# A change to a kernel

A Trainium2 kernel in raw Bass. Each change is traced through the code before it is run; then its result is given, and at the end why.

## The inputs

From the reference program:

~~~python
kernel_name = 'mk_audio_tower_d2_tok_audfeat512_r4_c8bde2'
~~~

The reference program's inputs, by name, type and shape:

~~~text
x: float32 [16, 750, 64]
L0_tok_W: float32 [128, 320]
L0_tok_b: float32 [128]
L0_tok_gamma: float32 [128]
L0_tok_beta: float32 [128]
L0_attn_Wg: float32 [384, 128]
L0_attn_bg: float32 [384]
L0_attn_Wlr: float32 [1, 128]
L0_attn_blr: float32 [1]
L0_attn_Wo: float32 [128, 128]
L0_attn_bo: float32 [128]
L0_ffn_gate_weight: float32 [128, 16]
L0_ffn_w1: float32 [16, 128, 128]
L0_ffn_b1: float32 [16, 128]
L0_ffn_w2: float32 [16, 128, 128]
L0_ffn_b2: float32 [16, 128]
L1_attn_video_embeds: float32 [64, 12, 128]
L1_attn_ln1_g: float32 [128]
L1_attn_ln1_b: float32 [128]
L1_attn_Wq: float32 [128, 128]
L1_attn_bq: float32 [128]
L1_attn_Wk: float32 [128, 128]
L1_attn_bk: float32 [128]
L1_attn_Wv: float32 [128, 128]
L1_attn_bv: float32 [128]
L1_attn_Wo: float32 [128, 128]
L1_attn_bo: float32 [128]
L1_attn_Wl: float32 [128, 128]
L1_attn_bl: float32 [128]
L1_attn_ln2_g: float32 [128]
L1_attn_ln2_b: float32 [128]
L1_attn_ln3_g: float32 [128]
L1_attn_ln3_b: float32 [128]
L1_ffn_gate_w: float32 [128, 8]
L1_ffn_gate_b: float32 [8]
L1_ffn_w1: float32 [8, 128, 256]
L1_ffn_b1: float32 [8, 256]
L1_ffn_w2: float32 [8, 256, 128]
L1_ffn_b2: float32 [8, 128]
~~~

## The kernel

This version passes the check below. Parts that the changes do not touch are left out, as marked.

~~~python
from contextlib import ExitStack
import numpy as np
import concourse.bass as bass
from concourse import mybir
ALU = mybir.AluOpType
ACT = mybir.ActivationFunctionType
F32 = mybir.dt.float32
BF16 = mybir.dt.bfloat16
AX_X = mybir.AxisListType.X
P = 128
B = 16
T_IN = 750
CTX = 5
T = T_IN - CTX + 1
C = 128
NC = 6
LAST = T - (NC - 1) * P
TP = NC * P
NCH = B * NC
PAIRS = B // 2
HALF_T = T // 2
EVEN = ((0, HALF_T + 1), (HALF_T + 1, HALF_T - 1))
GC = 3
GW = GC * P
# ... lines 25 to 29 left out
E1 = 8
NV = 64
FR = 12
NFREE = (384, T - 384)
EPS = 1e-5
def rows(c):
    return P if c < NC - 1 else LAST
class Ctx:
    pass
def phase_scope(nc, k):
# ... lines 40 to 42 left out
    def sb(name, shape, dt=F32):
        return stack.enter_context(nc.sbuf_tensor(name, shape, dt))
    def sem(name):
        taken.append(stack.enter_context(nc.semaphore(name)))
        return taken[-1]
# ... lines 48 to 52 left out
def conv_phase(nc, k):
    stack, sb, sem = phase_scope(nc, k)
    with stack:
# ... lines 56 to 58 left out
        RING = 3
        xh, xl = sb("c_xh", [P, RING, T_IN], F32R), sb("c_xl", [P, RING, T_IN], F32R)
# ... lines 61 to 68 left out
        conv_ps, conv_relu, stats = sem("conv_ps"), sem("conv_relu"), sem("conv_stats")
# ... lines 70 to 74 left out
        with nc.Block() as block:
# ... lines 76 to 124 left out
            def _(act):
# ... lines 126 to 139 left out
                for b in range(B):
                    if b + 2 < B:
                        high(b + 2)
                    for half in range(2):
                        act.wait_ge(conv_ps, 2 * b + half + 1)
                        at, wide = EVEN[half]
                        nc.scalar.activation(yT[:, b, at:at + wide], k.ps[:, b % 2 * 2 + half, 0:wide], ACT.Relu,
                                             bias=k.conv_b[:, 0:1]).then_inc(conv_relu, 1)
# ... lines 148 to 185 left out
        with nc.Block() as block:
# ... lines 187 to 190 left out
            def _(pool):
                for b in range(B):
                    pool.wait_ge(tr_ps, b + 1)
                    nc.gpsimd.tensor_scalar(yn[:, b % 2, 0:T], yT[:, b, :], bsc[:, 2:3], bsc[:, 3:4],
                                            ALU.mult, ALU.add).then_inc(yn_ready, 1)
            @block.vector
            def _(dve):
                def stats(b):
# ... lines 199 to 205 left out
                dve.wait_ge(counted, B)
            @block.tensor
            def _(pe):
                pe.sem_inc(tr_ps, 2)
# ... lines 210 to 219 left out
            def _(act):
                act.sem_inc(h_stored, 2)
                act.wait_ge(pads, 1)
                with act.Fori(0, PAIRS) as i:
                    for par in range(2):
# ... lines 225 to 229 left out
                        nc.scalar.activation(k.h[0:LAST, b, NC - 1, :],
                                             k.psf[0:LAST, o + 5 * P:o + 6 * P], ACT.Copy).then_inc(h_stored, 1)
def norm_phase(nc, k, tag, twice=False, shift=False):
    stack, sb, sem = phase_scope(nc, k)
    with stack:
# ... lines 235 to 239 left out
        with nc.Block() as block:
# ... lines 241 to 273 left out
            def _(act):
                act.wait_ge(chain, chain0 + 7)
                nc.scalar.activation(tmp[:, 2, :], tmp[:, 1, :], ACT.Sqrt, bias=k.eps[:, 0:1]).then_inc(rooted, 1)
                if twice:
                    act.wait_ge(chain, chain0 + 10)
                    nc.scalar.activation(tmp[:, 2, :], tmp[:, 3, :], ACT.Sqrt, bias=k.eps[:, 0:1]).then_inc(rooted, 1)
def over_pairs(eng, body):
# ... lines 281 to 286 stand in the diff
        self.xl = sb(tag + "xl", [P, 4, GC, P])
        self.xT = sb(tag + "xT", [P, 2, TP])
        self.normed, self.turned, self.moved = sem(tag + "normed"), sem(tag + "turned"), sem(tag + "moved")
    def norm(self, i, g, src):
        for j in range(GC):
            c = (g % 2) * GC + j
            at = i * (2 * NC) + ((g // 2) * NC + c)
# ... lines 294 to 313 left out
    def move(self, act, i, g, bank, scale=None, bias=None):
# ... lines 315 to 324 left out
def delta_phase(nc, k):
    stack, sb, sem = phase_scope(nc, k)
    with stack:
        BS = 16
        BIG = 2 * BS
# ... lines 330 to 332 left out
        xl = sb("d_xl", [P, 4, GC, P])
        yb = sb("yb", [P, 4, GC, P])
        xT = sb("d_xT", [P, 2, 2, TP])
# ... lines 336 to 379 left out
        def bc(row, n, w=P):
            return row[:, None, :].to_broadcast([P, n, w])
        def seq(t, par):
            return t[:, par * NC:(par + 1) * NC]
# ... lines 384 to 394 left out
        with nc.Block() as block:
            @block.vector
            def _(dve):
                def norm(i, g):
                    for j in range(GC):
                        c = (g % 2) * GC + j
                        at = i * (2 * NC) + ((g // 2) * NC + c)
# ... lines 402 to 469 left out
                def stats(i, par):
                    dve.wait_ge(h_ready, i * 4 + (2 * par + 2 + 4))
                    for c in range(NC):
                        at = i * (2 * NC) + (par * NC + c)
# ... lines 474 to 478 left out
                def body(i, p, before_last, last_pair):
                    q = 1 - p
                    more = not (before_last or last_pair)
                    for c in range(NC):
                        for par in range(2):
                            if c:
                                dve.wait_ge(r_ps, i * UP + ((c - 1) * 2 + par + 1))
                                nc.vector.tensor_tensor(R[:, par, :], kvl[:, p, par * NC + c, C:2 * C],
                                                        k.ps[:, par * 4, 0:P], ALU.subtract).then_inc(r_ready, 1)
                        for par in range(2):
                            dve.wait_ge(u_ps, i * 12 + (c * 2 + par + 1))
                            nc.vector.tensor_scalar(UU[:, par, P:2 * P], k.ps[:, par * 4, 0:P],
                                                    kvl[:, p, par * NC + c, 2 * C:2 * C + 1], None, ALU.mult)
                            nc.vector.tensor_copy(UU[:, par, 0:P], k.ps[:, par * 4, 0:P]).then_inc(u_ready, 1)
                        if c == 1 and not last_pair:
                            for par in range(2):
                                gram(i + 1, par)
                        if c in (3, 4) and more:
                            for g in (2 * c - 6, 2 * c - 5):
                                dve.wait_ge(turned, i * 4 + (g + 5))
                                norm(i + 2, g)
                    for par in range(2):
                        dve.wait_ge(m_ps, i * 2 + (par + 1))
                        nc.vector.tensor_tensor(bb[:, par, :], k.ps[:, par * 4, 0:P], k.bo0[:, :],
                                                ALU.add).then_inc(bb_ready, 1)
                    dve.wait_ge(bb_ready, i * 2 + 2)
                    for g in range(4):
                        par = g // 2
                        dve.wait_ge(y_ps, i * 4 + (g + 1))
                        dve.wait_ge(h_ready, i * 4 + (g + 1))
                        nc.vector.tensor_tensor(yb[:, g], k.ps[:, par * 4 + g % 2, 0:GW].rearrange("p (c t) -> p c t", t=P),
                                                bc(bb[:, par, :], GC), ALU.add).then_inc(yb_ready, 1)
                    if more:
                        part(i + 2, p, range(12))
                    if not last_pair:
                        levels(i + 1, False, p if more else None)
# ... lines 515 to 532 left out
            def _(pool):
# ... lines 534 to 545 left out
                def added(i):
# ... lines 547 to 559 left out
            def _(sp):
# ... lines 561 to 564 left out
                for i in range(PAIRS - 2):
# ... lines 566 to 568 left out
                    for b in range(P // BIG):
                        at = slice(b * BIG, (b + 1) * BIG)
# ... lines 571 to 584 left out
                    for b in range(P // BIG):
                        at = slice(b * BIG, (b + 1) * BIG)
                        sp.dma_start(D[at, :, at], k.blocks[1, b].rearrange("m j i -> j m i")).then_inc(db_out, 16)
            @block.scalar
            def _(act):
# ... lines 590 to 617 left out
                def body(i, p, before_last, last_pair):
                    q = 1 - p
                    for c in range(NC):
                        if c == 0 and not last_pair:
                            keys(i + 1, q)
                        for par in range(2):
                            act.wait_ge(sk_ps, i * 12 + (c * 2 + par + 1))
                            if c < NC - 1:
                                nc.scalar.activation(S[:, par, :], k.ps[:, par * 4 + 1, 0:P], ACT.Copy).then_inc(s_ready, 1)
                            else:
                                nc.scalar.activation(kvs[:, par, :], k.ps[:, par * 4 + 1, P:2 * P],
                                                     ACT.Copy).then_inc(kvs_ready, 1)
                        if c == 0 and not last_pair:
                            for par in range(2):
                                unit(par)
                    for par in range(2):
                        act.wait_ge(pt_ps, i * 2 + (par + 1))
                        nc.scalar.activation(PT[:, par, :], k.ps[:, par * 4, 0:P + 1], ACT.Copy).then_inc(pt_ready, 1)
                    for par in range(2):
                        act.wait_ge(m_ps, i * 2 + (par + 1))
                        nc.scalar.activation(M[:, par, :], k.ps[:, par * 4 + 1, 0:P], ACT.Copy).then_inc(m_ready, 1)
                    if not (before_last or last_pair):
                        keys_in(i + 2, p)
                    if not last_pair:
                        levels(i + 1)
# ... lines 643 to 654 left out
            def _(pe):
                def front(i, q, kind, x):
# ... lines 657 to 731 left out
                def body(i, p, before_last, last_pair):
# ... lines 733 to 790 left out
class ExpertOrder:
    TILES = 2 * E0 * CAP // P
    BATCHES = 6
    LEAD = 4
# ... lines 795 to 817 left out
    def parts(self, tile):
# ... lines 819 to 829 left out
    def front(self):
# ... lines 831 to 840 left out
    def units(self):
        out = []
        pieces, front = self.pieces(), self.front()
        N = len(pieces)
        ends = [lo + tile * P < E0 * CAP * (par + 1) == hi + tile * P for tile, par, lo, hi in pieces]
        parts = [2.5 if ends[(m + self.LEAD) % N] else 1 for m in range(N)]
        shares = [int(len(front) * sum(parts[:m]) / sum(parts)) for m in range(N)] + [len(front)]
        for at in range(self.LEAD - N, PAIRS * N):
# ... lines 849 to 872 left out
def expert_choice_phase(nc, k):
    stack, sb, sem = phase_scope(nc, k)
    with stack:
        F32R = mybir.dt.float32r
        HB = B // 2
        order = ExpertOrder()
        units = order.units()
        TILES = order.TILES
        HT = TILES * PAIRS // 2
# ... lines 882 to 905 left out
        gates = sb("gates", [P, 2 * HT])
# ... lines 907 to 912 left out
        lg_ps, lg_free, chain, expd = (sem(x) for x in ("lg_ps", "lg_free", "sm_chain", "sm_exp"))
# ... lines 914 to 918 left out
        t_ps, t_moved, hid_ps, hid_ready, o_ps, o_ready = (
# ... lines 920 to 933 left out
        with nc.Block() as block:
# ... lines 935 to 958 left out
            def _(dve):
                for i in range(HP):
                    for g in range(4):
# ... lines 962 to 964 left out
                        for j in range(GC):
                            at = chunk(i, g, j)
# ... lines 967 to 1013 left out
                for p, kind, x in units:
# ... lines 1015 to 1034 left out
                    elif kind == "added":
# ... lines 1036 to 1039 left out
                        if s == 0:
                            hh = k.h[:, b, 0:GC, :]
                            nc.vector.tensor_tensor(hh, hh, bank, ALU.add).then_inc(h_added, 1)
                        else:
                            hh = k.h[:, b, GC:NC - 1, :]
                            nc.vector.tensor_tensor(hh, hh, bank[:, 0:GC - 1, :], ALU.add)
                            hh = k.h[0:LAST, b, NC - 1, :]
# ... lines 1047 to 1080 left out
            def _(act):
                def normed(i, g):
                    act.wait_ge(nt.turned, (i - 1) * 4 + (g + 1))
                    act.wait_ge(kept[g], i * 16 * (1 + g % 2))
                    for j in range(GC):
                        at = chunk(i, g, j)
                        last = nc.scalar.activation(nt.xl[:, g, j, :], k.h[:, at // NC, at % NC, :], ACT.Identity,
                                                    bias=k.mean[:, at:at + 1], scale=k.rstd[:, at:at + 1])
                    last.then_inc(nt.normed, 1)
                def logits(i):
# ... lines 1091 to 1094 left out
                def exponent(hf):
                    act.wait_ge(chain, 5 * hf + 2)
                    part = z[:, hf * HCH:(hf + 1) * HCH, :]
                    nc.scalar.activation(part, part, ACT.Exp).then_inc(expd, 1)
# ... lines 1099 to 1272 left out
def video_phase(nc, k):
    stack, sb, sem = phase_scope(nc, k)
    with stack:
# ... lines 1276 to 1282 left out
        stats, rooted, chain, normed = sem("v_stats"), sem("v_root"), sem("v_chain"), sem("v_normed")
        vt_ps, vt_ready, k_ps, v_ps, laid, vd_ready = (
            sem(x) for x in ("vt_ps", "vt_ready", "vk_ps", "vv_ps", "v_laid", "vd_ready"))
        with nc.Block() as block:
# ... lines 1287 to 1318 left out
            def _(act):
# ... lines 1320 to 1322 left out
                nc.scalar.activation(vT[:, :], k.psf[:, 0:NC * P], ACT.Identity, scale=k.g1[:, 0:1],
                                     bias=k.b1n[:, 0:1]).then_inc(vt_ready, 1)
# ... lines 1325 to 1340 left out
def attention_phase(nc, k):
    stack, sb, sem = phase_scope(nc, k)
    with stack:
# ... lines 1344 to 1357 left out
        tree, summed, rd_ready, w_ready, a_ps, a_ready, o_ps, o_ready = (
            sem(x) for x in ("tree", "summed", "rd_ready", "aw_ready", "a_ps", "a_ready", "ao_ps", "ao_ready"))
        logged = sem("logged")
        ST = 2 * NC
# ... lines 1362 to 1379 left out
        with nc.Block() as block:
# ... lines 1381 to 1417 left out
            def _(act):
                def norm(i, g):
                    for j in range(GC):
                        c = (g % 2) * GC + j
                        at = i * ST + (g // 2) * NC + c
# ... lines 1423 to 1471 left out
            def _(pool):
                for n in range(NCH):
                    e, m = eb[:, n % 4], wide(n)
                    if n >= 2:
                        pool.wait_ge(summed, n - 1)
                    for s in range(3):
                        pool.wait_ge(e_ready, 3 * n + s + 1)
                        v = s * FB
                        nc.gpsimd.tensor_tensor(t1[:, n % 2, 0:m, 2 * s:2 * s + 2].rearrange("p t v -> p v t"),
                                                e[:, v:v + 2, 0:m], e[:, v + 2:v + 4, 0:m], ALU.add).then_inc(tree, 1)
            @block.tensor
            def _(pe):
# ... lines 1484 to 1492 left out
                for n in range(NCH + 5):
                    a = n - 4
                    logits, values = n < NCH, 0 <= a < NCH
# ... lines 1496 to 1536 left out
                    if 0 <= o < NCH:
# ... lines 1538 to 1540 left out
                        elif before:
                            pe.wait_ge(q_ready, before[0] * 4 + before[1] + 1)
                        elif o:
                            pe.wait_ge(o_ready, o)
                        nc.tensor.matmul(k.ps[:, 7, 0:P], ones[:, :], bo3[:, :], start=True, stop=False)
                        nc.tensor.matmul(k.ps[:, 7, 0:P], aT[:, o % 2, :], k.wo1[:, :],
                                         start=False, stop=True).then_inc(o_ps, 1)
# ... lines 1548 to 1554 stand in the diff
    def pair(self, last_pair):
        out = []
# ... lines 1557 to 1575 stand in the diff
    def bank(self, n):
        return (n + len(self.PROLOGUE)) % 4
    def vectors(self, pieces):
        return sum(kind in self.BY_VECTOR for kind, _, _ in pieces)
    def filled(self, i, n):
        return i * len(self.steady) + (len(self.PROLOGUE) + n + 1)
    def emptied(self, i, n, by_vector, last_pair=False):
        pieces = self.PROLOGUE + self.of(last_pair)[:n + 1]
        v, steady_v = self.vectors(pieces), self.vectors(self.steady)
        if by_vector:
            return i * steady_v + v
        return i * (len(self.steady) - steady_v) + (len(pieces) - v)
    def find(self, kind, x, par, last_pair=False):
        return next(n for n, (k, y, u) in enumerate(self.of(last_pair)) if (k, y) == (kind, x) and u // E1 == par)
def tail_phase(nc, k):
    stack, sb, sem = phase_scope(nc, k)
    with stack:
        F32R = mybir.dt.float32r
        order = TailOrder()
        PRO = len(order.PROLOGUE)
# ... lines 1596 to 1604 stand in the diff
        wl1 = sb("t_wl1", [P, C])
        stats = sb("t_stats", [P, 3, NC, 6])
        nv = sb("t_nv", [P, 4, NC])
        mean, rstd = sb("t_mean", [P, 3, NC]), sb("t_rstd", [P, 3, NC])
        lg, l2, pr, oh0, oh1 = (sb("t_" + x, [P, NC, E1]) for x in ("lg", "l2", "pr", "oh0", "oh1"))
        mx, pm = sb("t_mx", [P, 2, NC]), sb("t_pm", [P, NC])
        wt = sb("t_wt", [P, 2, P])
        minus_half = sb("t_minus_half", [P, NC])
        wT = sb("t_wT", [NC * E1, P])
        full, free, freed, o_ps, added = (sem(x) for x in ("t_full", "t_free", "t_freed", "t_o_ps", "t_added"))
        w_split, wl_ready, normed_o, normed_x = (sem(x) for x in ("t_w_split", "t_wl", "t_normed_o", "t_normed_x"))
# ... lines 1616 to 1621 stand in the diff
        b2 = k.b2_1[:].rearrange("p c d -> p (c d)")
        def bc(row):
            return row[:, None, :].to_broadcast([P, GC, P])
        def seq(i, q):
            return i * 2 + q
        def nth(i, q, each, n):
            return i * (2 * each) + (q * each + n)
# ... lines 1629 to 1632 left out
        def filled(i, kind, x, q):
            return order.filled(i, piece(kind, x, q))
        def emptied(i, kind, x, q):
            n = piece(kind, x, q)
            if n < 0:
                done = order.PROLOGUE[:n + PRO + 1]
                v = order.vectors(done)
                return v if kind in order.BY_VECTOR else len(done) - v
            return order.emptied(i, n, kind in order.BY_VECTOR)
        def group(ap):
            return ap.rearrange("p (c t) -> p c t", t=P)
        def bank_of(kind, x, q):
            return order.bank(piece(kind, x, q))
        with nc.Block() as block:
# ... lines 1647 to 1657 stand in the diff
                def norm_out(i, q):
                    for c in range(NC):
                        last = nc.vector.bn_stats(stats[:, 2, c, :], k.big[:, seq(i, q), c, :])
                    last.then_inc(small, 1)
# ... lines 1662 to 1667 left out
                def linear_sum(i, q):
                    for g in range(2):
                        dve.wait_ge(full, filled(i, "lin", g, q))
                        nc.vector.tensor_tensor(ol[:, g * GC:(g + 1) * GC, :],
                                                group(k.ps[:, bank_of("lin", g, q), 0:GW]), bc(k.bl), ALU.add).then_inc(freed, 1)
                    dve.wait_ge(freed, emptied(i, "lin", 1, q))
                    for c in range(NC):
                        last = nc.vector.bn_stats(stats[:, 0, c, :], ol[:, c, :])
                    last.then_inc(small, 1)
                def variance(i, q, w, n):
                    me, ve, mo, vo = (stats[:, w, :, x] for x in (1, 2, 4, 5))
                    dve.wait_ge(small, nth(i, q, SMALL, n))
                    nc.vector.tensor_tensor(nv[:, 0, :], me, mo, ALU.add)
                    nc.vector.tensor_tensor(nv[:, 1, :], me, mo, ALU.subtract)
                    nc.vector.tensor_tensor(nv[:, 2, :], ve, vo, ALU.add).then_inc(small, 1)
                    dve.wait_ge(small, nth(i, q, SMALL, n + 1))
                    nc.vector.tensor_scalar(mean[:, w, :], nv[:, 0, :], 0.5, None, ALU.mult)
                    nc.vector.tensor_tensor(nv[:, 3, :], nv[:, 1, :], nv[:, 1, :], ALU.mult)
                    nc.vector.tensor_scalar(nv[:, 2, :], nv[:, 2, :], 1.0 / C, EPS, ALU.mult, ALU.add).then_inc(small, 1)
                    dve.wait_ge(small, nth(i, q, SMALL, n + 2))
                    nc.vector.scalar_tensor_tensor(out=nv[:, 1, :], in0=nv[:, 3, :], scalar=0.25,
                                                   in1=nv[:, 2, :], op0=ALU.mult, op1=ALU.add).then_inc(varied, 1)
                    dve.wait_ge(rooted, nth(i, q, 3, ROOT[w]))
                def norm_sum(i, q):
# ... lines 1692 to 1694 left out
                    dve.wait_ge(small, nth(i, q, SMALL, 7))
                    for c in range(NC):
                        last = nc.vector.tensor_scalar(ol[:, c, :], ol[:, c, :], rstd[:, 0, c:c + 1],
                                                       mean[:, 0, c:c + 1], ALU.mult, ALU.add)
                        if c % GC == GC - 1:
                            last.then_inc(timed, 1)
# ... lines 1701 to 1715 stand in the diff
                            last.then_inc(normed_x, 1)
                prio = k.prio[:, None, :].to_broadcast([P, NC, E1])
                def wide(a):
                    return a[:, :, None].to_broadcast([P, NC, E1])
                def rank(i, q):
                    n = [0]
                    def link(ins):
                        n[0] += 1
                        ins.then_inc(ranked, 1)
                        dve.wait_ge(ranked, nth(i, q, RANKS, n[0]))
                    dve.wait_ge(full, filled(i, "logits", 0, q))
                    nc.vector.tensor_tensor(lg[:], k.ps[:, bank_of("logits", 0, q), 0:NC * E1].rearrange("p (c e) -> p c e", e=E1),
                                            k.gate_b[:, None, :].to_broadcast([P, NC, E1]), ALU.add).then_inc(freed, 1)
                    dve.wait_ge(freed, emptied(i, "logits", 0, q))
# ... lines 1730 to 1740 left out
                def weigh(i, q):
                    n = [RANKED]
                    def link(ins):
                        n[0] += 1
                        ins.then_inc(ranked, 1)
                        dve.wait_ge(ranked, nth(i, q, RANKS, n[0]))
                    dve.wait_ge(expd, nth(i, q, 1, 1))
                    dve.wait_ge(ranked, nth(i, q, RANKS, RANKED))
                    link(nc.vector.tensor_scalar(pm[:], mx[:, 0, :], 1.0, None, ALU.add))
                    link(nc.vector.reciprocal(mx[:, 1, :], pm[:]))
                    link(nc.vector.tensor_tensor(mx[:, 0, :], mx[:, 0, :], mx[:, 1, :], ALU.mult))
                    link(nc.vector.tensor_tensor(l2[:], oh1[:], wide(mx[:, 0, :]), ALU.mult))
                    link(nc.vector.tensor_tensor(pr[:], oh0[:], wide(mx[:, 1, :]), ALU.mult))
                    link(nc.vector.tensor_tensor(wt[:, q % 2, 0:NC * E1].rearrange("p (c e) -> p c e", e=E1), l2[:], pr[:],
# ... lines 1755 to 1761 stand in the diff
                        dve.wait_ge(full, order.filled(i, n))
                        nc.vector.tensor_tensor(hh, hh, group(k.ps[:, order.bank(n), 0:GW]), ALU.add).then_inc(freed, 1)
# ... lines 1764 to 1791 stand in the diff
                            norm_tokens(i, par + 1)
                        if e == 6 and not last_pair:
                            norm_out(i, par + 2)
                        if e == 7 and front:
                            rank(i, par + 1)
                        if u:
# ... lines 1798 to 1803 stand in the diff
                linear_sum(0, 0)
                norm_sum(0, 0)
# ... lines 1806 to 1813 stand in the diff
                    pool.wait_ge(varied, nth(i, q, 3, ROOT[w]))
                    nc.gpsimd.tensor_tensor(rstd[:, w, :], nv[:, 1, :], minus_half[:], ALU.pow).then_inc(rooted, 1)
                def front(i, q, first=False):
                    if first:
                        pool.wait_ge(w_split, 1)
                        pool.wait_ge(normed_o, 2)
                        nc.gpsimd.tensor_tensor(w1l[:], k.w1_1[:], w1h[:].bitcast(F32), ALU.subtract).then_inc(w_split, 1)
                    root(i, q, 0)
                    for g in range(2):
                        t = ol[:, g * GC:(g + 1) * GC, :]
                        pool.wait_ge(timed, nth(i, q, 2, g + 1))
                        nc.gpsimd.tensor_tensor(t, t, bc(k.g3), ALU.mult).then_inc(scaled, 1)
                        pool.wait_ge(scaled, nth(i, q, 4, 2 * g + 1))
                        nc.gpsimd.tensor_tensor(t, t, bc(k.b3n), ALU.add).then_inc(scaled, 1)
                    root(i, q, 1)
# ... lines 1829 to 1835 stand in the diff
                        root(i, 2, 2)
                        front(i, 2)
                        root(i, 3, 2)
                nc.gpsimd.memset(wt[:], 0.0).then_inc(zeroed, 1)
# ... lines 1840 to 1844 left out
                over_pairs(pool, body)
            @block.scalar
            def _(act):
                def empty(i, q, kind, x, bank):
                    if kind == "turn_o":
                        nc.scalar.activation(oT[x], k.ps[:, bank, 0:GW], ACT.Identity, scale=k.g2c[:, 0:1],
# ... lines 1851 to 1857 stand in the diff
                def body(i, last_pair):
                    for n, (kind, x, u) in enumerate(order.of(last_pair)):
                        if kind in order.BY_VECTOR:
# ... lines 1861 to 1866 stand in the diff
                        if x == 0:
                            act.wait_ge(o_ps, i * U + (u + 1))
# ... lines 1869 to 1883 stand in the diff
                def room(i, n, last_pair):
                    if n >= 4:
                        by_vector = order.of(last_pair)[n - 4][0] in order.BY_VECTOR
# ... lines 1887 to 1893 stand in the diff
                        for j in range(GC):
                            last = nc.tensor.transpose(k.ps[:, bank, j * P:(j + 1) * P], ol[:, x * GC + j, :], k.ident[:, :])
                    elif kind == "lin":
                        pe.wait_ge(free, emptied(i, "turn_o", x, q))
# ... lines 1898 to 1900 left out
                    elif kind == "turn_x":
                        pe.wait_ge(normed_x, nth(i, q, 2, x + 1))
                        for j in range(GC):
                            last = nc.tensor.transpose(k.ps[:, bank, j * P:(j + 1) * P], xl[:, x, j, :], k.ident[:, :])
                    elif kind == "logits":
# ... lines 1906 to 1912 stand in the diff
                    e = u % E1
# ... lines 1914 to 1927 stand in the diff
                        bank = order.bank(n)
                        room(i, n, last_pair)
                        if kind == "hidden":
                            f, s = divmod(x, 2)
                            g, w = par * 2 + s, NFREE[s]
                            if e == 0 and f == 0:
                                pe.wait_ge(split, nth(i, par, 2, s + 1))
                            ps = k.ps[:, bank, 0:w]
                            nc.tensor.matmul(ps, w1h[:, 2 * e + f, :], xh[:, g, 0:w], start=True, stop=False)
                            nc.tensor.matmul(ps, w1h[:, 2 * e + f, :], xlo[:, g, 0:w], start=False, stop=False)
                            nc.tensor.matmul(ps, w1l[:, 2 * e + f, :], xh[:, g, 0:w],
                                             start=False, stop=True).then_inc(full, 1)
                        elif kind == "wT":
                            pe.wait_ge(ranked, nth(i, par, RANKS, RANKS))
                            nc.tensor.transpose(k.ps[:, bank, 0:P], wt[:, par, :], k.ident[:, :]).then_inc(full, 1)
                        elif kind == "bias":
# ... lines 1944 to 1949 stand in the diff
                            if u:
                                output(i, u - 1, last_pair)
                    output(i, U - 1, last_pair)
                pe.sem_inc(o_ps, 2)
                pe.wait_ge(wl_ready, 1)
                for n, (kind, x, _) in enumerate(order.PROLOGUE):
                    if n >= 4:
                        prior = order.PROLOGUE[n - 4]
# ... lines 1958 to 1964 stand in the diff
        def sb(name, shape, dt=F32):
            return ctx.enter_context(nc.sbuf_tensor(name, shape, dt))
        k.out = out
        k.xT = a["xT"]
        k.ps = ctx.enter_context(nc.psum_tensor("banks", [P, 8, 512], F32))[:]
        k.psf = k.ps.rearrange("p b n -> p (b n)")
# ... lines 1971 to 1978 left out
        k.norm_chain, k.norm_rooted = (
            ctx.enter_context(nc.semaphore(x)) for x in ("norm_chain", "norm_rooted"))
        k.norm_past = (0, 0)
        k.stale = []
        first, rest = [], []
        def load(name, shape, dram, group=rest, dt=F32):
# ... lines 1985 to 1992 left out
        def col(name, src, group=rest):
            return load(name, [P, 1], a[src].rearrange("(p a) -> p a", a=1), group)
        def row(name, src, lo=0, n=C):
# ... lines 1996 to 1999 left out
        k.ident = load("ident", [P, P], a["ident"], first)
# ... lines 2001 to 2022 left out
        k.video = load("video", [P, NC, C], a["video"].rearrange("(c p) d -> p c d", p=P))
# ... lines 2024 to 2043 left out
        k.w1_1 = load("w1_1", [P, 2 * E1, P], a["L1_ffn_w1T"])
        k.w2_1 = load("w2_1", [P, 2 * E1, C], a["L1_ffn_w2"].rearrange("e (f p) d -> p (e f) d", p=P))
        k.b1_1 = load("b1_1", [P, 2 * E1], a["L1_ffn_b1T"])
        block_diagonal = [(k.b2_1[c * E1:(c + 1) * E1, c, :], a["L1_ffn_b2"]) for c in range(NC)]
        k.first_loads, k.rest_loads = first, rest
        k.zeroed_loads = block_diagonal + [(k.gate0[:, 0:E0], a["L0_ffn_gate_weight"])]
# ... lines 2050 to 2055 stand in the diff
        delta_phase(nc, k)
        norm_phase(nc, k, "n1", shift=True)
        expert_choice_phase(nc, k)
        norm_phase(nc, k, "n2", twice=True, shift=True)
        with ExitStack() as att:
            k.big = att.enter_context(nc.sbuf_tensor("o_all", [P, B, NC, C], F32))
# ... lines 2062 to 2118 left out
~~~

## The check

Each version is built for the chip and then run in the instruction-level simulator with its race detector on. The run must end, and the outputs must be finite and agree with the reference within bounds. A version can fail by a data race, a semaphore race, a deadlock, NaN or inf, wrong values, a read of memory that it has not written, or a refusal by the build. The simulator fills memory that was never written with NaN and refuses most reads of bytes that still belong to an earlier tile.

## Change 1, to the kernel above

~~~diff
--- before.py
+++ after.py
@@ -281,6 +281,11 @@
     with eng.Fori(0, PAIRS - 1) as i:
         body(i, False)
     body(PAIRS - 1, True)
+def first_then_pairs(eng, body):
+    body(0, False, True)
+    with eng.Fori(1, PAIRS - 1) as i:
+        body(i, False, False)
+    body(PAIRS - 1, True, False)
 class NormTranspose:
     def __init__(self, nc, k, tag, sb, sem):
         self.nc, self.k = nc, k
@@ -1548,7 +1553,7 @@
 class TailOrder:
     PROLOGUE = [("turn_o", 0, 0), ("turn_o", 1, 0), ("lin", 0, 0), ("lin", 1, 0), ("turn_x", 0, 0), ("turn_x", 1, 0),
                 ("logits", 0, 0)]
-    BY_VECTOR = ("lin", "logits", "bias")
+    BY_VECTOR = ("lin", "logits", "bias", "back")
     def __init__(self):
         self.steady, self.ending = self.pair(False), self.pair(True)
         assert len(self.steady) % 4 == 0
@@ -1557,19 +1562,22 @@
         for u in range(2 * E1):
             par, e = divmod(u, E1)
             front = not (last_pair and par)
-            out += [("hidden", x, u) for x in range(4)]
+            out += [("hidden", x, u) for x in range(2)]
+            if e == 0:
+                out.append(("wT", 0, u))
+            if e == 7 and front:
+                out.append(("logits", 0, u))
+            out += [("hidden", x, u) for x in range(2, 4)]
             if e == 0 and front:
                 out += [("turn_o", g, u) for g in range(2)]
             if e == 1 and front:
                 out += [("lin", g, u) for g in range(2)]
             if e == 2:
-                out.append(("wT", 0, u))
+                out += [("back", g, u) for g in range(2)]
             if e == 3:
                 out += [("bias", g, u) for g in range(2)]
             if e in (5, 6) and front:
                 out.append(("turn_x", e - 5, u))
-            if e == 7 and front:
-                out.append(("logits", 0, u))
         return out
     def of(self, last_pair):
         return self.ending if last_pair else self.steady
@@ -1596,9 +1604,11 @@
         w1h, w1l = sb("t_w1h", [P, 2 * E1, P], F32R), sb("t_w1l", [P, 2 * E1, P], F32R)
         xh, xlo = sb("t_xh", [P, 4, GW], F32R), sb("t_xlo", [P, 4, GW], F32R)
         xl = sb("t_xl", [P, 2, GC, P])
-        xT = sb("t_xT", [P, 4, GW])
+        xT = sb("t_xT", [P, 2, GW])
         ol = sb("t_ol", [P, NC, P])
-        hx = sb("t_hx", [P, NC, P])
+        wtb = sb("t_wtb", [P, 2, NC, P])
+        sums = sb("t_sums", [P, 2, TP])
+        parts = k.video[:].rearrange("p c d -> p (c d)")
         room = [t[:].rearrange("p e f -> p (e f)") for t in (k.w1_0, k.w2_0)]
         gb = [r[:, 0:2 * TP].rearrange("p (f t) -> p f t", f=2) for r in room]
         oT = [r[:, 2 * TP:2 * TP + GW] for r in room]
@@ -1616,6 +1626,9 @@
         small, varied, rooted, timed, scaled, summed, split = (
             sem(x) for x in ("t_small", "t_varied", "t_rooted", "t_timed", "t_scaled", "t_summed", "t_split"))
         ranked, expd, zeroed, halved = sem("t_ranked"), sem("t_expd"), sem("t_zeroed"), sem("t_halved")
+        gates_out, gates_in = sem("t_gates_out"), [sem(f"t_gates_in{q}") for q in range(2)]
+        folded, final = sem("t_folded"), sem("t_final")
+        MORE = E1 - 1
         U = 2 * E1
         SMALL, RANKS, RANKED = 10, 18, 12
         ROOT = (2, 3, 1)
@@ -1647,11 +1660,27 @@
             @block.sync
             def _(sp):
                 clear_stale(sp, k)
-                for b in range(B):
-                    sp.wait_ge(added, E1 * (b + 1) + 2)
+                def store(b):
+                    sp.wait_ge(final, b + 1)
                     sp.dma_start(k.out[b, 0:T - LAST, :].rearrange("(c p) d -> p c d", p=P),
                                  k.h[:, b, 0:NC - 1, :]).then_inc(k.stored, 16)
                     sp.dma_start(k.out[b, T - LAST:T, :], k.h[0:LAST, b, NC - 1, :]).then_inc(k.stored, 16)
+                for b in range(B):
+                    i, par = divmod(b, 2)
+                    last_pair = i == PAIRS - 1
+                    gates = k.gates[b % 2]
+                    sp.wait_ge(free, order.emptied(i, order.find("wT", 0, par, last_pair), False, last_pair))
+                    sp.dma_start(gates, wT[:]).then_inc(gates_out, 16)
+                    sp.wait_ge(gates_out, 16 * (b + 2))
+                    for e in range(E1):
+                        n = b * E1 + e
+                        if n >= 2:
+                            sp.wait_ge(added, n + 1)
+                        row = gates.rearrange("(c e) t -> e c t", e=E1)[e]
+                        sp.dma_start(wtb[:, n % 2], row.partition_broadcast(P)).then_inc(gates_in[n % 2], 16)
+                        if e == 5 and b:
+                            store(b - 1)
+                store(B - 1)
                 sp.wait_ge(k.stored, 32 * B)
             @block.vector
             def _(dve):
@@ -1701,15 +1730,15 @@
                 def norm_tokens(i, q):
                     for g in range(2):
                         dve.wait_ge(scaled, nth(i, q, 4, 2 * g + 2))
-                        nc.vector.tensor_tensor(hx[:, g * GC:(g + 1) * GC, :], k.h[:, seq(i, q), g * GC:(g + 1) * GC, :],
-                                                ol[:, g * GC:(g + 1) * GC, :], ALU.add).then_inc(summed, 1)
+                        hh = k.h[:, seq(i, q), g * GC:(g + 1) * GC, :]
+                        nc.vector.tensor_tensor(hh, hh, ol[:, g * GC:(g + 1) * GC, :], ALU.add).then_inc(summed, 1)
                     dve.wait_ge(summed, nth(i, q, 2, 2))
                     for c in range(NC):
-                        last = nc.vector.bn_stats(stats[:, 1, c, :], hx[:, c, :])
+                        last = nc.vector.bn_stats(stats[:, 1, c, :], k.h[:, seq(i, q), c, :])
                     last.then_inc(small, 1)
                     variance(i, q, 1, 8)
                     for c in range(NC):
-                        last = nc.vector.tensor_scalar(xl[:, c // GC, c % GC, :], hx[:, c, :],
+                        last = nc.vector.tensor_scalar(xl[:, c // GC, c % GC, :], k.h[:, seq(i, q), c, :],
                                                        mean[:, 1, c:c + 1], rstd[:, 1, c:c + 1],
                                                        ALU.subtract, ALU.mult)
                         if c % GC == GC - 1:
@@ -1755,7 +1784,6 @@
                                                  ALU.add))
                     assert n[0] == RANKS
                 def bias(i, q, last_pair):
-                    dve.wait_ge(added, i * U + (q * E1 + 2 + 2))
                     for g in range(2):
                         hh = k.h[:, seq(i, q), g * GC:(g + 1) * GC, :]
                         n = order.find("bias", g, q, last_pair)
@@ -1764,28 +1792,55 @@
                 def gated(i, u, last_pair):
                     par, e = divmod(u, E1)
                     dve.wait_ge(o_ps, i * U + (u + 3))
+                    dve.wait_ge(gates_in[u % 2], i * (8 * U) + 16 * (u // 2 + 1))
                     if e:
-                        dve.wait_ge(added, i * U + (u + 2))
-                    if e == 2:
-                        dve.wait_ge(freed, order.emptied(i, order.find("bias", 1, par, last_pair), True, last_pair))
-                    for c in range(NC):
-                        n = rows(c)
-                        o = 2048 + (u % 2) * 1024 + c * P
-                        hh = k.h[0:n, seq(i, par), c, :]
-                        last = nc.vector.scalar_tensor_tensor(out=hh, in0=k.psf[0:n, o:o + P],
-                                                              scalar=wt[0:n, par, c * E1 + e:c * E1 + e + 1],
-                                                              in1=hh if e else hx[0:n, c, :], op0=ALU.mult, op1=ALU.add)
+                        dve.wait_ge(folded, i * (2 * MORE) + (par * MORE + e))
+                    acc = sums[:, par]
+                    gate = wtb[:, u % 2].rearrange("p c t -> p (c t)")
+                    for s in range(2):
+                        at = slice(s * GW, s * GW + NFREE[s])
+                        last = nc.vector.tensor_tensor(parts[:, at] if e else acc[:, at],
+                                                       k.ps[:, 4 + u % 2 * 2 + s, 0:NFREE[s]], gate[:, at], ALU.mult)
                     last.then_inc(added, 1)
-                def body(i, last_pair):
+                    if e:
+                        dve.wait_ge(added, i * U + (u + 3))
+                        for s in range(2):
+                            at = slice(s * GW, s * GW + NFREE[s])
+                            last = nc.vector.tensor_tensor(acc[:, at], acc[:, at], parts[:, at], ALU.add)
+                        last.then_inc(folded, 1)
+                def returned(b, i, n, last_pair, biased):
+                    dve.wait_ge(freed, biased)
+                    bank = group(k.ps[:, order.bank(n), 0:GW])
+                    dve.wait_ge(full, order.filled(i, n))
+                    hh = k.h[:, b, 0:GC, :]
+                    nc.vector.tensor_tensor(hh, hh, bank, ALU.add).then_inc(freed, 1)
+                    bank = group(k.ps[:, order.bank(n + 1), 0:GW])
+                    dve.wait_ge(full, order.filled(i, n + 1))
+                    hh = k.h[:, b, GC:NC - 1, :]
+                    nc.vector.tensor_tensor(hh, hh, bank[:, 0:GC - 1, :], ALU.add).then_inc(final, 1)
+                    hh = k.h[0:LAST, b, NC - 1, :]
+                    nc.vector.tensor_tensor(hh, hh, bank[0:LAST, GC - 1, :], ALU.add).then_inc(freed, 1)
+                def back(i, par, last_pair, first):
+                    n = order.find("back", 0, par, last_pair)
+                    if first and par == 0:
+                        dve.sem_inc(freed, 2)
+                    elif par:
+                        returned(seq(i, 0), i, n, last_pair,
+                                 order.emptied(i, order.find("bias", 1, 0, last_pair), True, last_pair))
+                    else:
+                        returned(seq(i, -1), i, n, last_pair, order.emptied(i, -1, True) - 1)
+                def body(i, last_pair, first):
                     for u in range(U):
                         par, e = divmod(u, E1)
                         front = not (last_pair and par)
-                        if e == 1:
+                        if e == 0:
                             weigh(i, par)
-                            if front:
-                                linear_sum(i, par + 1)
+                        if e == 1 and front:
+                            linear_sum(i, par + 1)
                         if e == 2 and front:
                             norm_sum(i, par + 1)
+                        if e == 2:
+                            back(i, par, last_pair, first)
                         if e == 3:
                             bias(i, par, last_pair)
                         if e == 4 and front:
@@ -1798,6 +1853,7 @@
                             gated(i, u - 1, last_pair)
                     gated(i, U - 1, last_pair)
                 dve.sem_inc(added, 2)
+                dve.sem_inc(folded, 1)
                 dve.wait_ge(zeroed, 1)
                 nc.vector.tensor_tensor(wl1[:], k.wl[:], k.ident[:], ALU.add).then_inc(wl_ready, 1)
                 norm_out(0, 0)
@@ -1806,8 +1862,11 @@
                 norm_tokens(0, 0)
                 norm_out(0, 1)
                 rank(0, 0)
-                over_pairs(dve, body)
-                dve.wait_ge(added, B * E1 + 2)
+                first_then_pairs(dve, body)
+                end = len(order.ending)
+                returned(B - 1, PAIRS - 1, end, True,
+                         order.emptied(PAIRS - 1, order.find("bias", 1, 1, True), True, True))
+                dve.wait_ge(freed, order.emptied(PAIRS - 1, end - 1, True, True) + 2)
             @block.gpsimd
             def _(pool):
                 def root(i, q, w):
@@ -1829,7 +1888,7 @@
                     for g in range(2):
                         x = q % 2 * 2 + g
                         pool.wait_ge(free, emptied(i, "turn_x", g, q))
-                        nc.gpsimd.tensor_tensor(xlo[:, x], xT[:, x], xh[:, x].bitcast(F32), ALU.subtract).then_inc(split, 1)
+                        nc.gpsimd.tensor_tensor(xlo[:, x], xT[:, g], xh[:, x].bitcast(F32), ALU.subtract).then_inc(split, 1)
                 def body(i, last_pair):
                     front(i, 1)
                     if not last_pair:
@@ -1851,7 +1910,7 @@
                                              bias=k.b2c[:, 0:1]).then_inc(free, 1)
                     elif kind == "turn_x":
                         at = q % 2 * 2 + x
-                        nc.scalar.activation(xT[:, at], k.ps[:, bank, 0:GW], ACT.Copy)
+                        nc.scalar.activation(xT[:, x], k.ps[:, bank, 0:GW], ACT.Copy)
                         nc.scalar.activation(xh[:, at], k.ps[:, bank, 0:GW], ACT.Copy).then_inc(free, 1)
                     elif kind == "wT":
                         nc.scalar.activation(wT[:], k.ps[0:NC * E1, bank, 0:P], ACT.Copy).then_inc(free, 1)
@@ -1861,6 +1920,8 @@
                             continue
                         par, e = divmod(u, E1)
                         act.wait_ge(full, order.filled(i, n))
+                        if kind == "wT":
+                            act.wait_ge(gates_out, i * 32 + (par * 16 + 16))
                         if kind != "hidden":
                             empty(i, par + 1, kind, x, order.bank(n))
                             continue
@@ -1869,15 +1930,19 @@
                         f, s = divmod(x, 2)
                         nc.scalar.activation(gb[u % 2][:, f, s * GW:s * GW + NFREE[s]], k.ps[:, order.bank(n), 0:NFREE[s]],
                                              ACT.Relu, bias=k.b1_1[:, 2 * e + f:2 * e + f + 1]).then_inc(free, 1)
-                        if x == 3 and e == 0:
-                            act.wait_ge(ranked, nth(i, par, RANKS, RANKED))
-                            nc.scalar.activation(mx[:, 0, :], pm[:], ACT.Exp).then_inc(expd, 1)
+                        if x == 3 and e == E1 - 1 and not (last_pair and par):
+                            exponent(i, par + 1)
+                def exponent(i, q):
+                    act.wait_ge(ranked, nth(i, q, RANKS, RANKED))
+                    nc.scalar.activation(mx[:, 0, :], pm[:], ACT.Exp).then_inc(expd, 1)
+                act.sem_inc(gates_out, 16)
                 nc.scalar.preload_act_table_set("exp_and_others")
                 nc.scalar.activation(w1h[:], k.w1_1[:], ACT.Copy).then_inc(w_split, 1)
                 for n, (kind, x, _) in enumerate(order.PROLOGUE):
                     if kind not in order.BY_VECTOR:
                         act.wait_ge(full, n + 1)
                         empty(0, 0, kind, x, n % 4)
+                exponent(0, 0)
                 over_pairs(act, body)
             @block.tensor
             def _(pe):
@@ -1887,7 +1952,7 @@
                         pe.wait_ge(freed if by_vector else free, order.emptied(i, n - 4, by_vector, last_pair))
                     else:
                         pe.wait_ge(free, order.emptied(i, -1, False))
-                        pe.wait_ge(freed, order.emptied(i, -1, True) - (n < 3))
+                        pe.wait_ge(freed, order.emptied(i, -1, True) - (n < 1))
                 def fill(i, q, kind, x, bank):
                     if kind == "turn_o":
                         pe.wait_ge(normed_o, nth(i, q, 2, x + 1))
@@ -1906,7 +1971,7 @@
                         pe.wait_ge(free, emptied(i, "turn_x", 1, q))
                         for c in range(NC):
                             last = nc.tensor.matmul(k.ps[:, bank, c * E1:(c + 1) * E1],
-                                                    xT[:, q % 2 * 2 + c // GC, (c % GC) * P:(c % GC + 1) * P],
+                                                    xT[:, c // GC, (c % GC) * P:(c % GC + 1) * P],
                                                     k.gate1[:, :], start=True, stop=True)
                     last.then_inc(full, 1)
                 def output(i, u, last_pair):
@@ -1914,14 +1979,21 @@
                     done = max(n for n, (kind, _, v) in enumerate(order.of(last_pair)) if kind == "hidden" and v == u)
                     pe.wait_ge(free, order.emptied(i, done, False, last_pair))
                     pe.wait_ge(added, i * U + (u + 1))
-                    for c in range(NC):
+                    for s in range(2):
+                        w = NFREE[s]
+                        for f in range(2):
+                            last = nc.tensor.matmul(k.ps[:, 4 + u % 2 * 2 + s, 0:w], k.w2_1[:, 2 * e + f, :],
+                                                    gb[u % 2][:, f, s * GW:s * GW + w], start=(f == 0), stop=(f == 1))
+                    last.then_inc(o_ps, 1)
+                def turn_back(par, x, bank):
+                    acc = sums[:, par]
+                    for j in range(GC):
+                        c = x * GC + j
                         n = rows(c)
-                        o = 2048 + (u % 2) * 1024 + c * P
-                        for f in range(2):
-                            last = nc.tensor.matmul(k.psf[0:n, o:o + P], gb[u % 2][:, f, c * P:c * P + n],
-                                                    k.w2_1[:, 2 * e + f, :], start=(f == 0), stop=(f == 1))
-                    last.then_inc(o_ps, 1)
-                def body(i, last_pair):
+                        last = nc.tensor.transpose(k.ps[0:n, bank, j * P:(j + 1) * P], acc[:, c * P:c * P + n],
+                                                   k.ident[:, :])
+                    last.then_inc(full, 1)
+                def body(i, last_pair, first):
                     pieces = order.of(last_pair)
                     for n, (kind, x, u) in enumerate(pieces):
                         par, e = divmod(u, E1)
@@ -1944,6 +2016,12 @@
                             pe.wait_ge(free, order.emptied(i, order.find("wT", 0, par, last_pair), False, last_pair))
                             nc.tensor.matmul(k.ps[:, bank, 0:GW], wT[:, :], b2[:, x * GW:(x + 1) * GW],
                                              start=True, stop=True).then_inc(full, 1)
+                        elif kind == "back":
+                            if first and par == 0:
+                                pe.sem_inc(full, 1)
+                            else:
+                                pe.wait_ge(folded, i * (2 * MORE) + (par * MORE + 1))
+                                turn_back(1 - par, x, bank)
                         else:
                             fill(i, par + 1, kind, x, bank)
                         if n + 1 == len(pieces) or pieces[n + 1][2] != u:
@@ -1958,7 +2036,12 @@
                         pe.wait_ge(freed if prior[0] in order.BY_VECTOR else free, emptied(0, prior[0], prior[1], 0))
                     fill(0, 0, kind, x, n % 4)
                 pe.wait_ge(w_split, 2)
-                over_pairs(pe, body)
+                first_then_pairs(pe, body)
+                end = len(order.ending)
+                pe.wait_ge(free, order.emptied(PAIRS - 1, end - 1, False, True))
+                pe.wait_ge(folded, B * MORE + 1)
+                for x in range(2):
+                    turn_back(1, x, order.bank(end + x))
 def audio_tower(nc, a, out):
     k = Ctx()
     with ExitStack() as ctx:
@@ -2050,6 +2133,7 @@
         k.identb = sb("identb", [P, P], BF16)
         k.xs = nc.dram_tensor("xs", (B * T, C), F32, kind="Internal").ap()
         k.blocks = nc.dram_tensor("blocks", (2, 4, 12, 32, 32), F32, kind="Internal").ap()
+        k.gates = nc.dram_tensor("token_gates", (2, NC * E1, P), F32, kind="Internal").ap()
         k.lists = nc.dram_tensor("lists", (2, 2, E0 * (B // 2) * CAP), F32, kind="Internal").ap()
         conv_phase(nc, k)
         norm_phase(nc, k, "n0")
~~~

### Trace

1. Hunks in order.
- `first_then_pairs` peels trip 0 for DVE and PE.
- `TailOrder`: "back" joins BY_VECTOR; wT moves to e=0, logits move inside e=7, and two "back" pieces come at e=2.
- Buffers: `xT` drops to 2 slots, `hx` goes, `wtb` and `sums` arrive, and `parts` reuses `k.video`.
- Semaphores: `gates_out`, `gates_in[2]`, `folded`, `final`.
- sp writes wT to DRAM `k.gates`, broadcasts rows into `wtb`, and stores on `final`.
- `norm_tokens` adds into `k.h` in place; `bias` loses its `added` wait.
- `gated` becomes multiply, then add into `sums`; `returned` and `back` add the turned sums to `k.h`.
- ACT: `wT` waits on `gates_out`, and the exponent moves to e=7.
- PE: `output` has tokens on the free axis; `turn_back` is added, with a last pair of transposes after the loop.

2. Piece counts. Steady: 64 hidden + 4 turn_o + 4 lin + 2 wT + 4 back + 4 bias + 4 turn_x + 2 logits = 88, divisible by 4. By vector 14, by scalar 74. Prologue: 3 and 4. Ending drops 7, so `end` = 81 and the last turned banks are (81+7)%4 = 0 and 1. Their prior users are pieces 77 and 78, hidden, and `pe.wait_ge(free, order.emptied(PAIRS - 1, end - 1, False, True))` covers them.

3. `room` with n<4. Steady ends h0 (83), h1 (84), logits (85), h2, h3. n=0 follows piece 84, so `- (n < 1)` is enough; n=1 follows logits and waits for the full count. At i=0, n=0 follows PROLOGUE[3], lin 1, the second freed increment: 3-1 = 2. Right.

4. Vector release order: lin at e=1, back at e=2, bias at e=3, logits at e=7. DVE issues `linear_sum`, `back`, `bias`, `rank` in that order, so the `freed` numbers agree. `returned` adds two to `freed` per call, and the first trip replaces them with `dve.sem_inc(freed, 2)`. Before that, `linear_sum` has waited on `freed` through `emptied(i, "lin", 1, q)`, so no DVE increment of `freed` is still outstanding there.

5. `pe.sem_inc(full, 1)` at i=0, u=2. Pieces: 0-6 for u=0, 7-12 for u=1, 13-16 hidden, 17-18 back. `room(0,17)` waits for piece 13 to be emptied. Can the increment land while matmuls 14, 15 and 16 run? The Trainium skill's PSUM page says a sequencer-only increment waits for dispatch, not completion. If `sem_inc` is such an instruction, full goes from 21 to 22 early, and ACT's wait for piece 14 (0+7+14+1 = 22) is met before its matmul lands. All increments come from PE, and whether `sem_inc` trails the queue is not printed. Stays open as a possible semaphore race.

6. Gates. For batch b, sp waits for the emptied wT, writes `k.gates[b % 2]`, then waits 16(b+2) on `gates_out`, which starts at 16 from ACT. ACT's wT overwrite waits for 32i+16par+16 = 16(b+1), the previous batch's DMA. Reuse of the DRAM half: at the end of batch b-1, `added` ≥ n+1 with n=8(b-1)+7 means units through n-2 are finished, so batch b-2 has been consumed entirely. Closed.

7. `wtb[:, n % 2]`: `added` ≥ n+1 with a start of 2 means unit n-2 has finished. `gates_in` wait: u=0 16, u=15 128, next pair +128 = 8·U. One DMA per semaphore is in flight. The skill asks for a DMA semaphore to be 0 at first use; `gates_out` is 16, raised by ACT, and its waits count that 16.

8. `sums` and `parts`. `folded` starts at 1; before e=1 of batch 0 the wait is 1, at e=7 it is 7, for batch 1 e=1 it is 8. So `parts` is free before each rewrite, and `added` ≥ u+3 makes the product visible before the add. `sums[:, 0]` is turned at u=10 and rewritten only at the next pair's u=0, after `returned` waited on `full`. The read range ends at 640+106 = 746, which is what the second slice writes (384+362).

9. Shapes: `output` gives [128 D, tokens] in banks 4-7, at most 384 fp32 columns, with start on f=0 in each bank. `turn_back` gives [n, 128] in banks 0-3. DVE reads only one PSUM input per instruction. Legal.

10. Deadlock? At u=8 PE's wT waits for `weigh`, which needs `expd`. ACT issues that after hidden x=3 of u=7, whose o_ps need is output(5), issued after u=6. `rank` precedes `gated(i, 6)` on DVE. PE's back at u=10 needs folds from `gated(7)`, run at u=8. sp's store at e=5 needs `final` from e=2. No cycle.

11. `xT` with two slots: ACT's overwrite at e=5 and 6 follows hidden pieces that waited on `split`, so Pool's read of the earlier batch is over; PE's logits are older still.

12. Stores. `returned` has three DVE writes of `k.h`: chunks 0-2 with `freed`, chunks 3-4 with `.then_inc(final, 1)`, and chunk 5 rows 0:LAST with `.then_inc(freed, 1)`. `store` waits only `sp.wait_ge(final, b + 1)`, then its second DMA reads `k.h[0:LAST, b, NC - 1, :]`. Does anything cover the third write? For the batches stored in the loop, `store(b - 1)` comes at e=5 after `added` ≥ 8b+6, meaning unit 8b+3 has finished; that `gated` is issued at e=4, behind `back` at e=2, and on a strict FIFO engine it is later. Covered.

13. For b=15 the call is `store(B - 1)` after the loop. The last sp wait on `added` was n=127, value 128: unit 125. The final `returned` comes after `gated(15)`. `final` reaches 16 when the chunk 3-4 add completes, with the chunk 5 add behind it. sp then issues both DMAs with no wait on `freed`; DVE's own closing wait on `freed` does not hold sp. The DMA read of chunk 5 and the DVE write of it are unordered.

14. Weighing: step 13 is an unordered pair on every schedule, a read of `k.h` SBUF against a DVE write, though a slow DMA start may still fetch right values. Step 5 would be met earlier, but depends on how `sem_inc` is ordered behind the PE queue. Everything else closes. The forecast is a data race on the last batch's final chunk, with a semaphore race on `full` as the second possibility.

Verdict before the run: it fails with a data race (chance of passing: 12 in 100).

### Result

The version failed with a semaphore race.

~~~text
SemaphoreRace: PE (I-24727) increments semaphore 242:t_full from 24 to 25 and is not ordered after Activation (I-24139)'s wait for it >= 22, which can be met by PE (I-24717) (incremented it to 22) and also by this update: on hardware the wait may pass after either.
~~~

## Trying a fix

Step 5 found it: `pe.sem_inc(full, 1)` for piece 17 is the 24-to-25 update, and matmul 14 supplies the counted 22. The increment needs all earlier `full` increments landed, so PE waits first. Step 13's unordered last store is mended too, by a wait on `freed`.

~~~diff
--- before.py
+++ after.py
@@ -1681,4 +1681,5 @@
                         if e == 5 and b:
                             store(b - 1)
+                sp.wait_ge(freed, order.emptied(PAIRS - 1, len(order.ending) - 1, True, True) + 2)
                 store(B - 1)
                 sp.wait_ge(k.stored, 32 * B)
@@ -2019,4 +2020,5 @@
                         elif kind == "back":
                             if first and par == 0:
+                                pe.wait_ge(full, order.filled(i, n) - 1)
                                 pe.sem_inc(full, 1)
                             else:
~~~

`filled(0, 17) - 1` is 24, so the bare increment follows pieces 14 to 16; piece 18 waits for 25. Both counts come from work already issued on PE. The `freed` total equals DVE's closing wait, so it is reachable and covers the chunk 5 add. DVE's `sem_inc(freed, 2)` already follows a wait. The remaining risk is a hidden fault in left-out lines or in the new gate path. Chance of passing: 83 in 100.

The patched version passed the check.

The run confirms that both waits together pass; the patched version was not run on a chip. The wait on `full` cures the fault at the price of holding PE at piece 17 until matmuls 14 to 16 land, in trip 0 only. An increment ordered after Activation's waits for pieces 14 to 16 would be safe too. The wait on `freed` holds both DMAs of the last store, though the first reads only chunks 0 to 4. No run tested that hunk alone, so its need rests on the code.

## Why change 1 failed

The deciding rule is in the Trainium skill's PSUM page: semaphore operations are sequencer instructions, which wait for earlier work to be dispatched, not completed. An uncounted increment is safe when it is ordered after the wait, or after the increments that the wait counted; this one was ordered after neither. Before the change the printed increments of `full` stood on matmuls and transposes, which complete in program order, and none was bare.

A chip could be harmed: Activation could read a PSUM bank that matmul 14 is still writing, giving stale data or a bank collision.

The trace in hindsight. Step 5 found the exact mechanism and the exact 22, then left it open with "whether `sem_inc` trails the queue is not printed". That was the error. The PSUM page lists semaphore operations among the sequencer-only instructions, and says such an increment may fire while the matmul is in flight, so the step could have closed as a fault. The printed `pe.sem_inc(o_ps, 2)` and `pe.sem_inc(tr_ps, 2)` stand ahead of the loops as seeds, unlike this one amid running pieces.

Step 14 then ranked step 13 above it, although step 5's pair is unordered on every schedule too and is met in trip 0, while step 13's comes after the last pair. Step 13's arithmetic recounts correctly, and its race on `store(B - 1)` is real by the code. No run shows it: the first check stopped earlier, and the patched version adds a wait on `freed` before that store.

To carry over. When a bare semaphore increment stands among increments attached to engine instructions, as in this peeled trip, check it against each wait that does not count it: it is safe when it is ordered after that wait, or after the increments which that wait counted. Program order on the engine gives neither while those earlier increments may still be in flight.
